# A change to a kernel

A Trainium2 kernel in Tile. Each change is traced through the code before it is run; then its result is given, and at the end why.

## The inputs

The reference program's inputs, by name, type and shape:

~~~text
L0_attn_x: float32 [4, 512, 256]
L0_attn_W_K: float32 [16, 128, 256]
L0_attn_W_Q: float32 [16, 128, 256]
L0_attn_W_V: float32 [16, 128, 256]
L0_attn_W_O: float32 [256, 2048]
L0_ffn_down_w: float32 [256, 128]
L0_ffn_down_b: float32 [128]
L0_ffn_up_w: float32 [128, 256]
L0_ffn_up_b: float32 [256]
L0_ffn_router_w: float32 [256, 8]
L0_ffn_router_b: float32 [8]
L0_ffn_shared_w1: float32 [128, 128]
L0_ffn_shared_b1: float32 [128]
L0_ffn_shared_w2: float32 [128, 128]
L0_ffn_shared_b2: float32 [128]
L0_ffn_core_w: float32 [256, 256]
L0_ffn_core_b: float32 [256]
L0_ffn_e0_w1: float32 [128, 128]
L0_ffn_e0_b1: float32 [128]
L0_ffn_e0_w2: float32 [128, 128]
L0_ffn_e0_b2: float32 [128]
L0_ffn_e1_w1: float32 [128, 256]
L0_ffn_e1_b1: float32 [256]
L0_ffn_e1_w2: float32 [256, 128]
L0_ffn_e1_b2: float32 [128]
L0_ffn_e2_w1: float32 [128, 384]
L0_ffn_e2_b1: float32 [384]
L0_ffn_e2_w2: float32 [384, 128]
L0_ffn_e2_b2: float32 [128]
L0_ffn_e3_w1: float32 [128, 512]
L0_ffn_e3_b1: float32 [512]
L0_ffn_e3_w2: float32 [512, 128]
L0_ffn_e3_b2: float32 [128]
L0_ffn_e4_w1: float32 [128, 128]
L0_ffn_e4_b1: float32 [128]
L0_ffn_e4_w2: float32 [128, 128]
L0_ffn_e4_b2: float32 [128]
L0_ffn_e5_w1: float32 [128, 256]
L0_ffn_e5_b1: float32 [256]
L0_ffn_e5_w2: float32 [256, 128]
L0_ffn_e5_b2: float32 [128]
L0_ffn_e6_w1: float32 [128, 384]
L0_ffn_e6_b1: float32 [384]
L0_ffn_e6_w2: float32 [384, 128]
L0_ffn_e6_b2: float32 [128]
L0_ffn_e7_w1: float32 [128, 512]
L0_ffn_e7_b1: float32 [512]
L0_ffn_e7_w2: float32 [512, 128]
L0_ffn_e7_b2: float32 [128]
L0_c: float32 [4, 256]
L0_wmod: float32 [256, 1536]
~~~

## The kernel

This version passes the check below. Parts that the changes do not touch are left out, as marked.

~~~python
from contextlib import ExitStack
import numpy as np
import concourse.bass as bass
import concourse.tile as tile
from concourse import mybir
from concourse.bass import ts
from concourse.masks import make_causal_mask, make_identity
from concourse._compat import with_exitstack
F32 = mybir.dt.float32
F32R = mybir.dt.float32r
AF = mybir.ActivationFunctionType
ALU = mybir.AluOpType
AX = mybir.AxisListType
PSUM = bass.MemoryType.PSUM
P = 128
B, S, D = 4, 512, 256
H, DH = 16, 128
NT = S // P
DC = D // P
HG = 4
NG = H // HG
L = 128
HID = (128, 256, 384, 512, 128, 256, 384, 512)
E = len(HID)
NCH = sum(HID) // P
COST_LAMBDA = 1e-07
LN_EPS = 1e-05
SCALE = 1.0 / DH**0.5
MASKED = -1e10
BIG = 3e38
ORDER = (3, 2, 0, 6, 4, 5, 1, 7)
WHOLE = (1, 3, 6, 8, 11, 13, 16, 18)
PARTED = tuple(i for i in range(NCH) if i not in WHOLE)
PLACE = tuple(sum(HID[:e]) // P + c for e in ORDER for c in range(HID[e] // P))
def runs(blocks):
    out = []
    for x in blocks:
        if out and x == sum(out[-1]):
            out[-1][1] += 1
        else:
            out.append([x, 1])
    return out
N1, N2 = 0, NCH
UNITS = {
# ... lines 45 to 49 left out
    "whole": ([N2 + PLACE[i] for i in WHOLE], False),
    "shared": ([2 * NCH, 2 * NCH + 1], True),
    "up": ([2 * NCH + 2, 2 * NCH + 3], False),
    "core": (list(range(2 * NCH + 4, 2 * NCH + 8)), True),
    "down": ([2 * NCH + 8, 2 * NCH + 9], True),
}
C_B1, C_B2, C_DOWN = 0, NCH + 1, NCH + 1 + E + 1
C_END = C_DOWN + 1
R_ROUTER, R_COST, R_DESC = 2 * D, 2 * D + E, 2 * D + 2 * E
R_END = R_DESC + E
E_AT = (256, 0, 384, 768)
E_STEP = 384
E_END = 1280
R = 32
NB = P // R
PAIR_AT = (0, 4, 7, 9)
PAIRS = 10
X = PAIRS * R
X_LAST = PAIR_AT[NT - 1] * R
LAST_USE = {f"second{u}": PARTED[4 * u + 3] for u in range(len(PARTED) // 4)}
LAG = 3
FFN_LAG = 3
FFN_OUT = 6
FFN_CORE = (19, 20)
BEFORE3 = 4
EARLY = 2
TO_PART = tuple(u for u, (_, in_parts) in UNITS.items() if in_parts)
PART_AT = (7, 9, 11, 20, 22, 24, 26, 36, 38, 40, 42)
LATE_UNITS = (
    ("first3", "wu", 0),
    ("second2", "aTh", 2),
    ("first4", "wu", 4),
    ("core", "wu", 4),
    ("shared", "T", 5),
    ("up", "vf", 6),
)
@with_exitstack
def adaln_attention_moe_kernel(
    ctx: ExitStack,
    tc: tile.TileContext,
    x: bass.AP,
# ... lines 91 to 100 left out
):
    nc = tc.nc
    const = ctx.enter_context(tc.tile_pool(name="const", bufs=1))
    work = ctx.enter_context(tc.tile_pool(name="work", bufs=2))
    small = ctx.enter_context(tc.tile_pool(name="small", bufs=2))
    psum = ctx.enter_context(tc.tile_pool(name="psum", bufs=2, space=PSUM))
    dram = ctx.enter_context(tc.tile_pool(name="dram", bufs=1, space=bass.MemoryType.DRAM))
    def mm3(o, w, m, start: bool, stop: bool):
        (wh, wl), (mh, ml) = w, m
        nc.tensor.matmul(o, lhsT=wl, rhs=mh, start=start, stop=False)
        nc.tensor.matmul(o, lhsT=wh, rhs=ml, start=False, stop=False)
        nc.tensor.matmul(o, lhsT=wh, rhs=mh, start=False, stop=stop)
    def f32(a: bass.AP) -> bass.AP:
        return a.bitcast(F32)
    def rest(eng, lo, full, hi):
        return eng.tensor_tensor(lo, full, f32(hi), ALU.subtract)
    ctx.enter_context(tc.manual_schedule(engines={mybir.EngineType.PE}))
    xs = []
    for b in range(B):
        xs.append(const.tile([P, NT, D], F32, tag=f"x{b}", name=f"x{b}"))
    def load_x(b: int, pieces: int = 1):
        n = NT // pieces
        for i in range(pieces):
            r0 = b * S + i * n * P
            nc.sync.dma_start(
                xs[b][:, i * n : (i + 1) * n, :],
                x[r0 : r0 + n * P, :].rearrange("(t p) d -> p t d", p=P),
            )
    load_x(0, 2)
    cT = const.tile([P, DC, B], F32, tag="cT", name="cT")
    nc.sync.dma_start(cT, c_t.rearrange("(c p) b -> p c b", p=P))
    wm = {}
    def load_wm(n: int):
        for c in range(DC):
            tag = ("zh", "zl")[c]
            wm[n, c] = work.tile([P, 512], F32, tag=tag, name=f"wmod_{n}_{c}", bufs=3)
            nc.sync.dma_start(wm[n, c], wmod[ts(c, P), ts(n, 512)])
    def load_runs(to: bass.AP, src: list):
        at = 0
        for a in src:
            nc.sync.dma_start(to[:, at : at + a.shape[-1]], a)
            at += a.shape[-1]
    def load_unit(src, nm: str, early: bool = False):
        st = work.tile([P, 512], F32, tag="stage", name=f"st_{nm}")
        nc.sync.dma_start(st, src)
        u = const.tile([P, 2, 512], F32R, tag="wu", name=nm, bufs=10)
        hi, lo = u[:, 0], u[:, 1]
        if early:
            nc.scalar.copy(hi, st)
        else:
            nc.gpsimd.tensor_scalar(hi, st, 1.0, 1.0, ALU.mult, ALU.mult)
        rest(nc.gpsimd, lo, st, hi)
        return hi, lo
    def part(u, at: int, n: int):
        return u[0][:, at : at + n], u[1][:, at : at + n]
# ... lines 156 to 160 left out
    gb1 = const.tile([P, NCH], F32, tag="gb1", name="gb1")
    parts_d: dict[str, bass.AP] = {}
    wf_t: dict[str, bass.AP] = {}
    def wf_runs(u: str):
        return [wf[:, at * P : (at + n) * P] for at, n in runs(UNITS[u][0])]
    staged: dict[str, bass.AP] = {}
    def stage_wf(u: str):
        n = len(UNITS[u][0]) * P
        staged[u] = work.tile([P, 512], F32, tag="stage", name=f"st_wf_{u}")[:, :n]
        load_runs(staged[u], wf_runs(u))
    def part_wf(u: str):
        n = len(UNITS[u][0]) * P
        st = staged[u]
        d = parts_d[u] = dram.tile([P, 3, n], F32, tag=f"wfp_{u}", name=f"wfp_{u}")
        if u.startswith("second"):
            nc.sync.dma_start(d[:, 2, :], st)
        hi = work.tile([P, 512], F32R, tag="stage", name=f"hi_wf_{u}")[:, :n]
        nc.scalar.copy(hi, st)
        nc.sync.dma_start(d[:, 0, :], f32(hi))
        rest(nc.gpsimd, st.bitcast(F32R), st, hi)
        nc.sync.dma_start(d[:, 1, :], st)
    def load_wf(u: str, tag: str = "wu"):
        blocks, in_parts = UNITS[u]
        n = len(blocks) * P
        pool, bufs = (const, 10) if tag == "wu" else (work, 3 if tag == "vf" else 2)
        if not in_parts:
            wf_u[u] = pool.tile([P, n], F32, tag=tag, name=f"wf_{u}", bufs=bufs)
            load_runs(wf_u[u], wf_runs(u))
            return
        t = wf_t[u] = pool.tile([P, 2, 512], F32, tag=tag, name=f"wf_{u}", bufs=bufs)
        wf_u[u] = t[:, 0, :n].bitcast(F32R), t[:, 1, :n].bitcast(F32R)
        if u.startswith("second"):
            nc.sync.dma_start(t[:, 1, :n], parts_d[u][:, 2, :])
        else:
            load_parts(u)
    def load_parts(u: str):
        n = len(UNITS[u][0]) * P
        nc.sync.dma_start(wf_t[u][:, :, :n], parts_d[u][:, :2, :])
    sc_e = small.tile([P, DC, B], F32, bufs=1, tag="silu_e", name="sc_e")
# ... lines 200 to 202 left out
    sc = small.tile([P, DC, B], F32, bufs=1, tag="silu", name="sc")
    nc.vector.tensor_mul(sc, cT, sc_e)
    ct = const.tile([P, C_END], F32, tag="cols", name="cols")
# ... lines 206 to 217 left out
    rt = const.tile([P, R_END - R_ROUTER], F32, tag="rows", name="rows")
    nc.sync.dma_start(rt, rows[R_ROUTER:].partition_broadcast(P))
    router_w = const.tile([P, DC, 2 * E], F32, tag="router", name="router")
    nc.vector.memset(router_w, 0.0)
    nc.sync.dma_start(router_w[:, :, :E], router.rearrange("p (c n) -> p c n", n=E))
    minus_half = const.tile([P, NT], F32, tag="minus_half", name="minus_half")
    nc.gpsimd.memset(minus_half, -0.5)
    ident = const.tile([P, P], F32, tag="ident", name="ident")
    make_identity(nc, ident)
    mask = const.tile([P, NT, P], F32, tag="mask", name="mask")
# ... lines 228 to 230 left out
    def mod_w(c: int, f: int, n: int) -> bass.AP:
        return wm[f // 512, c][:, f % 512 : f % 512 + n]
    modT = const.tile([P, 8, B], F32, tag="modT", name="modT")
    def modulation(which: int):
        pt = psum.tile([P, 4, B], F32, tag="pj", name=f"pt_mod_{which}", bufs=3)
# ... lines 236 to 247 left out
    gates_d = dram.tile([B, 2, D], F32, tag="gates", name="gates_d")
    def make_gates():
        pm = psum.tile([B, 2, D], F32, tag="pj", name="pm", bufs=3)
# ... lines 251 to 259 left out
        g = work.tile([B, 2, D], F32, tag="kh", name="g_raw")
        nc.scalar.copy(g, pm)
        sgn = work.tile([B, 2, D], F32, tag="kl", name="g_sgn")
        nc.vector.tensor_scalar(sgn, g, 0.0, 2.0, ALU.is_ge, ALU.mult)
        mag = work.tile([B, 2, D], F32, tag="tmp", name="g_mag")
        nc.vector.tensor_scalar(mag, g, -1.0, None, ALU.mult)
        nc.vector.scalar_tensor_tensor(mag, mag, 0.25, g, op0=ALU.max, op1=ALU.max)
        gates = work.tile([B, 2, D], F32, tag="tmp", name="gates")
        nc.vector.scalar_tensor_tensor(gates, sgn, 1.0, mag, op0=ALU.subtract, op1=ALU.mult)
        nc.sync.dma_start(gates_d, gates)
    def gate_rows(b: int, which: int):
        t = const.tile([P, D], F32, tag=f"gate{b}", name=f"gate_{b}_{which}")
        nc.sync.dma_start(t, gates_d[b, which].partition_broadcast(P))
        return t
    def normed(b: int, which: int):
        st = small.tile([P, NT, 6], F32, tag="st", name=f"st_{b}_{which}")
        mv = small.tile([P, NT, 2], F32, tag="mv", name=f"mv_{b}_{which}")
        for t in range(NT):
            nc.vector.bn_stats(st[:, t, :], xs[b][:, t, :])
        for t in range(NT):
            nc.vector.bn_aggr(mv[:, t, :], st[:, t, :])
        rstd = small.tile([P, NT], F32, tag="rstd", name=f"rstd_{b}_{which}")
        nc.gpsimd.tensor_scalar(rstd, mv[:, :, 1], LN_EPS, 1.0, ALU.add, ALU.mult)
        nc.gpsimd.tensor_tensor(rstd, rstd, minus_half, ALU.pow)
        xn = work.tile([P, DC, NT, P], F32, tag="xn", name=f"xn_{b}_{which}", bufs=1)
        for t in range(NT):
            nc.vector.tensor_scalar(
                xn[:, :, t, :],
                xs[b][:, t, :].rearrange("p (c d) -> p c d", c=DC),
                mv[:, t, 0:1],
                rstd[:, t : t + 1],
                ALU.subtract,
                ALU.mult,
            )
        return xn
    recent: dict[str, mybir.Instruction] = {}
    xns: dict[tuple[int, int], bass.AP] = {}
    hT: dict[int, tuple] = {}
    h2T: dict[int, tuple] = {}
    def modulated(b: int, which: int):
        xn = xns[b, which]
        hi = const.tile([P, DC, S], F32R, tag=f"hTh{b}", name=f"hTh_{b}_{which}")
        lo = const.tile([P, DC, S], F32R, tag=f"hTl{b}", name=f"hTl_{b}_{which}")
        (h2T if which else hT)[b] = hi, lo
        first = not (b or which)
        whole = []
        for c in range(DC):
            ptr = psum.tile([P, S], F32, tag="pj", name=f"ptn_{b}_{which}_{c}", bufs=3)
            for t in range(NT):
                nc.tensor.transpose(ptr[:, ts(t, P)], xn[:, c, t, :], ident)
            scale = modT[:, 4 * which + 2 + c, b : b + 1]
            shift = modT[:, 4 * which + c, b : b + 1]
            if c and not first:
                nc.scalar.activation(ptr, ptr, AF.Identity, bias=shift, scale=scale)
            else:
                nc.vector.tensor_scalar(ptr, ptr, scale, shift, ALU.mult, ALU.add)
            whole.append(ptr)
            for d in (c,) if not first else range(DC) if c == DC - 1 else ():
                nc.scalar.copy(hi[:, d, :], whole[d])
                recent["norm"] = rest(nc.vector, lo[:, d, :], whole[d], hi[:, d, :]).ins
            yield
    gate_a: dict[int, bass.AP] = {}
    vs: dict[tuple[int, int], tuple] = {}
    def norm_batch(b: int, which: int):
        if which and b > 1:
            with tc.issue_after(recent["hidden"]):
                xns[b, which] = normed(b, which)
            return
        xns[b, which] = normed(b, which)
    def gate_attention(b: int):
        gate_a[b] = gate_rows(b, 0)
    def values(b: int, pr: int, u: int):
        hh, hl = hT[b]
        if u == 0:
            vs[b, pr] = (
                work.tile([P, NT - 1, 2 * DH], F32R, tag="vh", name=f"vh_{b}_{pr}", bufs=3),
                work.tile([P, NT - 1, 2 * DH], F32R, tag="vl", name=f"vl_{b}_{pr}", bufs=3),
                work.tile([P, 2 * DH], F32, tag="vf", name=f"vf_{b}_{pr}", bufs=3),
            )
        vh, vl, vf = vs[b, pr]
        pv = psum.tile([P, 2, 2 * DH], F32, tag="pj", name=f"pv_{b}_{pr}_{u}", bufs=3)
        for t in range(2):
            tok = ts(2 * u + t, P)
            for c in range(DC):
                mm3(
                    pv[:, t, :],
                    (hh[:, c, tok], hl[:, c, tok]),
                    part(wv_u[pr], c * 2 * DH, 2 * DH),
                    c == 0,
                    c == DC - 1,
                )
        n = 2 if u == 0 else 1
        s = slice(2 * u, 2 * u + n)
        nc.scalar.copy(vh[:, s, :], pv[:, :n, :])
        rest(nc.vector, vl[:, s, :], pv[:, :n, :], vh[:, s, :])
        if u:
            nc.scalar.copy(vf, pv[:, 1, :])
    def project(b: int, h: int, w: int):
        hh, hl = hT[b]
        nm = "qk"[w]
        pp = psum.tile([P, S], F32, tag="pj", name=f"p{nm}_{b}_{h}", bufs=3)
# ... lines 361 to 369 left out
        first = work.tile([P, P], F32, tag=f"{nm}f", name=f"{nm}f_{b}_{h}")
        hi = work.tile([P, S - f], F32R, tag=f"{nm}h", name=f"{nm}h_{b}_{h}")
        lo = work.tile([P, S - f], F32R, tag=f"{nm}l", name=f"{nm}l_{b}_{h}")
# ... lines 373 to 376 left out
    def weights(b: int, h: int, q, k):
        e = work.tile([P, E_END], F32, tag="e", name=f"e_{b}_{h}")
        nm = small.tile([P, NT], F32, tag="nmax", name=f"nmax_{b}_{h}", bufs=4)
        tot = small.tile([P, NT], F32, tag="tot", name=f"tot_{b}_{h}", bufs=4)
        inv = small.tile([P, NT], F32, tag="inv", name=f"inv_{b}_{h}", bufs=4)
        for t in range(NT):
            n = (t + 1) * P
            ps = psum.tile([P, S], F32, tag="sc", name=f"ps_{b}_{h}_{t}")
# ... lines 385 to 407 left out
    def turned(b: int, h: int, e):
        tb = work.tile([P, NB, X], F32, tag="T", name=f"T_{b}_{h}")
# ... lines 410 to 420 left out
        moved = dram.tile([NB, R, NB, X], F32, tag="moved", name=f"moved_{b}_{h}")
# ... lines 422 to 425 left out
        aT = work.tile([P, NB, X], F32, tag="aT", name=f"aT_{b}_{h}", bufs=3)
        nc.sync.dma_start(aT, moved.rearrange("i s a x -> (i s) a x"))
        return aT
    def parted(b: int, h: int, aT):
        hi = work.tile([P, NB, X_LAST], F32R, tag="aTh", name=f"aTh_{b}_{h}")
        full = aT[:, :, :X_LAST]
        nc.scalar.copy(hi, full)
        lo = full.bitcast(F32R)
        rest(nc.gpsimd, lo, full, hi)
        return hi, lo, aT[:, :, X_LAST:]
    def mixed(b: int, h: int, aT):
        hi, lo, last = aT
        vh, vl, vf = vs[b, h // 2]
        d = ts(h % 2, DH)
        pz = psum.tile([P, NB, NT, R], F32, tag="av", name=f"pz_{b}_{h}", bufs=1)
        for c in range(NT - 1):
            s = slice(PAIR_AT[c] * R, PAIR_AT[c + 1] * R)
            mm3(pz[:, :, c:, :], (vh[:, c, d], vl[:, c, d]), (hi[:, :, s], lo[:, :, s]), c == 0, False)
        nc.tensor.matmul(pz[:, :, NT - 1, :], lhsT=vf[:, d], rhs=last, start=False, stop=True)
        zh = work.tile([P, S], F32R, tag="zh", name=f"zh_{b}_{h}", bufs=3)
        zl = work.tile([P, S], F32R, tag="zl", name=f"zl_{b}_{h}", bufs=3)
        by_block = "p (t a r) -> p a t r"
        recent["z"] = nc.scalar.copy(zh.rearrange(by_block, a=NB, r=R), pz).ins
        rest(
            nc.vector,
            zl.rearrange(by_block, a=NB, r=R),
            pz,
            zh.rearrange(by_block, a=NB, r=R),
        )
        return zh, zl
    def pair(a: bass.AP) -> bass.AP:
        return a.unsqueeze(1).to_broadcast([P, 2, a.shape[-1]])
    outs: dict[tuple[int, int], list] = {}
    def project_out(b: int, h: int, z):
        g, j = h // HG, h % HG
        if j == 0:
            outs[b, g] = [
                psum.tile([P, 2, D], F32, tag=f"po{u}", name=f"po_{b}_{g}_{u}", bufs=1)
                for u in range(NT // 2)
            ]
        for u, po in enumerate(outs[b, g]):
            for t in range(2):
                tok = ts(2 * u + t, P)
                mm3(
                    po[:, t, :],
                    (z[0][:, tok], z[1][:, tok]),
                    part(wo_u[h // 2], (h % 2) * D, D),
                    j == 0 and t == 0,
                    j == HG - 1 and t == 1,
                )
            if j == HG - 1:
                tmp = work.tile([P, 2, D], F32, tag="tmp", name=f"tmp_{b}_{g}_{u}")
                nc.vector.tensor_tensor(tmp, po, pair(gate_a[b]), ALU.mult)
                xu = xs[b][:, 2 * u : 2 * u + 2, :]
                nc.gpsimd.tensor_tensor(xu, xu, tmp, ALU.add)
    routed: dict[int, bass.AP] = {}
    last_exps: dict[str, mybir.Instruction] = {}
    def route(b: int):
        n = S // R
        def each(a: bass.AP) -> bass.AP:
            return a.unsqueeze(2).to_broadcast([R, n, E])
        def row(a: bass.AP) -> bass.AP:
            return a.unsqueeze(1).to_broadcast([R, n, E])
        def t2(nm):
            return small.tile([P, n], F32, tag=f"r_{nm}", name=f"r_{nm}_{b}", bufs=1)[:R]
        pl = psum.tile([P, S], F32, tag="pj", name=f"pl_{b}", bufs=3)[:R]
        parts = [(c, a) for c in range(DC) for a in h2T[b]]
        for i, (c, a) in enumerate(parts):
            nc.tensor.matmul(
                pl, lhsT=rw[:, c], rhs=a[:, c, :], start=i == 0, stop=i == len(parts) - 1
            )
        lt = work.tile([P, S], F32, tag="stage", name=f"lt_{b}")[:R]
        nc.vector.transpose(lt, pl)
        lt3 = lt.rearrange("p (j e) -> p j e", e=R)
        lg = small.tile([P, n * E], F32, tag="r_lg", name=f"r_lg_{b}", bufs=1)[:R]
        lg = lg.rearrange("p (j e) -> p j e", e=E)
        nc.vector.tensor_tensor(lg, lt3[:, :, :E], lt3[:, :, E : 2 * E], ALU.add)
        ex, s, hot1, gt = (
            lt[:, i * n * E : (i + 1) * n * E].rearrange("p (j e) -> p j e", e=E) for i in range(4)
        )
        nc.vector.tensor_tensor(lg, lg, row(rbias[:R]), ALU.add)
        m, sm, f, g1, g2 = (t2(nm) for nm in ("m", "sm", "f", "g1", "g2"))
        desc = rt[:R, R_DESC - R_ROUTER : R_DESC - R_ROUTER + E]
        def top(hot):
            nc.vector.tensor_reduce(m, lg, AX.X, ALU.max)
            nc.vector.tensor_tensor(lg, lg, each(m), ALU.subtract)
            nc.vector.scalar_tensor_tensor(s, lg, 0.0, row(desc), op0=ALU.is_ge, op1=ALU.mult)
            nc.vector.tensor_reduce(f, s, AX.X, ALU.max)
            nc.vector.tensor_tensor(hot, s, each(f), ALU.is_equal)
        def exp(to, a, spare):
            if b == 0:
                last_exps["route"] = nc.scalar.activation(to, a, AF.Exp).ins
                return
            nc.scalar.activation(to, a, AF.Tanh, scale=0.5)
            nc.vector.tensor_scalar(spare, to, -1.0, 1.0, ALU.mult, ALU.add)
            nc.vector.reciprocal(spare, spare)
            nc.vector.scalar_tensor_tensor(to, to, 1.0, spare, op0=ALU.add, op1=ALU.mult)
        top(hot1)
        exp(ex, lg, gt)
        nc.vector.tensor_reduce(sm, ex, AX.X, ALU.add)
        nc.vector.reciprocal(sm, sm)
        nc.vector.scalar_tensor_tensor(lg, hot1, -BIG, lg, op0=ALU.mult, op1=ALU.add)
        top(gt)
        exp(g1, m, g2)
        nc.vector.scalar_tensor_tensor(g1, g1, 1.0, sm, op0=ALU.subtract, op1=ALU.mult)
        nc.scalar.activation(g1, g1, AF.Tanh, scale=-0.5)
        nc.vector.tensor_scalar(g2, g1, -0.5, 0.5, ALU.mult, ALU.add)
        nc.vector.tensor_scalar(g1, g1, 0.5, 0.5, ALU.mult, ALU.add)
        nc.vector.tensor_tensor(hot1, hot1, each(g1), ALU.mult)
        nc.vector.tensor_tensor(gt, gt, each(g2), ALU.mult)
        ge = s.rearrange("p j e -> p (j e)")
        nc.vector.tensor_tensor(
            ge.rearrange("p (e j) -> p j e", e=E), hot1, gt, ALU.add
        )
        turned_gt = ex.rearrange("p j e -> p (j e)")
        nc.vector.transpose(turned_gt, ge)
        gates_e = dram.tile([E, S], F32, tag=f"gates_e{b}", name=f"gates_e_{b}")
# ... lines 543 to 547 left out
    def w1(i: int):
        return part(wf_u[f"first{i // 4}"], (i % 4) * P, P) if i < NCH else part(
            wf_u["shared"], 0, P
        )
    def w2(i: int, b: int):
        if i == NCH:
            return part(wf_u["shared"], P, P)
        if i in WHOLE:
            return wf_u["whole"][:, ts(WHOLE.index(i), P)]
        k = PARTED.index(i)
        if b == 0:
            return wf_t[f"second{k // 4}"][:, 1, ts(k % 4, P)]
        return part(wf_u[f"second{k // 4}"], (k % 4) * P, P)
    idle = const.tile([P, E], F32, tag="idle", name="idle")
    cvec = const.tile([P, 1], F32, tag="cvec", name="cvec")
    def idle_output(e: int, mine: list[int]):
        pc = psum.tile([P, 1], F32, tag="pj", name=f"pc_{e}", bufs=3)
        for n, i in enumerate(mine):
            at = PLACE[i]
            nc.tensor.matmul(
                pc, lhsT=w2(i, 0), rhs=gb1[:, at : at + 1], start=n == 0, stop=n == len(mine) - 1
            )
        nc.vector.tensor_copy(idle[:, e : e + 1], pc)
    def constant():
        b2s = small.tile([P, 2], F32, tag="b2s", name="b2s", bufs=1)
        nc.vector.tensor_reduce(b2s[:, :1], ct[:, C_B2 : C_B2 + E], AX.X, ALU.add)
        nc.vector.scalar_tensor_tensor(
            b2s[:, :1], ct[:, C_B2 + E : C_B2 + E + 1], 0.1, b2s[:, :1], op0=ALU.mult, op1=ALU.add
        )
        nc.vector.tensor_reduce(b2s[:, 1:], idle, AX.X, ALU.add)
        nc.vector.tensor_tensor(cvec, b2s[:, :1], b2s[:, 1:], ALU.add)
    def output_bias():
        out_b = work.tile([P, 2, D], F32, tag="tmp", name="out_b")
        nc.sync.dma_start(
            out_b.rearrange("p k d -> p (k d)"), rows[:R_ROUTER].partition_broadcast(P)
        )
        obias = const.tile([P, D], F32, tag="mask", name="obias")
        nc.gpsimd.tensor_tensor(obias, out_b[:, 0, :], out_b[:, 1, :], ALU.add)
        return obias
    begun: dict[int, mybir.Instruction] = {}
    def before_chunks(b: int):
        hh, hl = h2T[b]
        pd = psum.tile([P, S], F32, tag="pj", name=f"pd_{b}", bufs=3)
        for c in range(DC):
            mm3(pd, part(wf_u["down"], c * L, L), (hh[:, c, :], hl[:, c, :]), c == 0, c == DC - 1)
        with ExitStack() as after:
            for i in last_exps.values() if b == 0 else ():
                after.enter_context(tc.issue_after(i))
            nc.scalar.activation(pd, pd, AF.Gelu, bias=ct[:, C_DOWN : C_DOWN + 1])
        ghh = work.tile([P, S], F32R, tag="vh", name=f"ghh_{b}", bufs=3)
        ghl = work.tile([P, S], F32R, tag="vl", name=f"ghl_{b}", bufs=3)
        nc.vector.tensor_copy(ghh, pd)
        begun[b] = rest(nc.vector, ghl, pd, ghh).ins
        return ghh, ghl
    prepared: dict[int, tuple] = {}
    HALVES = (slice(0, S // 2), slice(S // 2, S))
    class Mixture:
        def __init__(self, b: int):
            self.b = b
            self.hidden_in = prepared[b]
            self.oacc = work.tile([P, S], F32, tag="kh", name=f"oacc_{b}")
            self.gx = [
                work.tile([P, DC, S], F32R, tag="aT", name=f"gx{k}_{b}", bufs=3) for k in "hl"
# ... lines 611 to 624 left out
        def first(self, k: int, at: int):
            b = self.b
            e, c, n = self.order[k]
            if e < E and c == 0:
                self.spreads[e] = work.tile(
                    [P, S], F32, tag="spread", name=f"spread_{b}_{e}", bufs=2
                )
                nc.sync.dma_start(self.spreads[e], routed[b][e].partition_broadcast(P))
            third = b and at % 3 == 2
            ph = psum.tile(
                [P, S], F32, tag="av" if third else "sc", name=f"ph_{b}_{k}", bufs=1 if third else 2
            )
            mm3(ph, w1(k), self.hidden_in, True, True)
            bias = b1[:, NCH:] if e == E else b1[:, PLACE[k] : PLACE[k] + 1]
            if k in WHOLE or (not b and k < NCH):
                tag = "aTh" if b and WHOLE.index(k) % 3 == 2 else "qh"
                if not b:
                    tag = ("qh", "e")[k % 2]
                hid = work.tile([P, S], F32, tag=tag, name=f"hid_{b}_{k}")
                recent["hidden"] = nc.scalar.activation(
                    hid, ph, AF.Gelu, bias=bias
                ).ins
                return k, hid
            hid = work.tile([P, S], F32, tag="e", name=f"hid_{b}_{k}")
            nc.scalar.activation(hid, ph, AF.Gelu, bias=bias)
            self.parted += 1
            tag = "v" if self.parted % 4 == 3 else "z"
            ah = work.tile([P, S], F32R, tag=f"{tag}h", name=f"ah_{b}_{k}", bufs=3)
            al = work.tile([P, S], F32R, tag=f"{tag}l", name=f"al_{b}_{k}", bufs=3)
            if e == E:
                nc.scalar.activation(ah, hid, AF.Copy, scale=0.1)
                nc.vector.scalar_tensor_tensor(
                    al, hid, 0.1, f32(ah), op0=ALU.mult, op1=ALU.subtract
                )
            else:
                recent["hidden"] = nc.scalar.copy(ah, hid).ins
                recent["parted"] = rest(nc.vector, al, hid, ah).ins
            return k, (ah, al)
        def second(self, k: int, act, s: slice = slice(0, S)):
            b = self.b
            e, c, n = self.order[k]
            if c == 0:
                mine = (b or self.place[e] > 3) and s.start == 0
                self.accs[e, s.start] = psum.tile(
                    [P, s.stop - s.start],
                    F32,
                    tag=f"po{self.place[e] % 2}" if mine else "pj",
                    name=f"acc_{b}_{e}_{s.start}",
                    bufs=1 if mine else 3,
                )
            acc = self.accs[e, s.start]
            if k in WHOLE or (not b and k < NCH):
                nc.tensor.matmul(acc, lhsT=w2(k, b), rhs=act[:, s], start=c == 0, stop=c == n - 1)
            else:
                mm3(acc, w2(k, b), [a[:, s] for a in act], c == 0, c == n - 1)
            if c == n - 1:
                if b == 0 and e < E:
                    idle_output(e, list(range(k - n + 1, k + 1)))
                    for u in [u for u, at in LAST_USE.items() if k - n < at <= k]:
                        load_parts(u)
                self.expert(e, s)
        def expert(self, e: int, s: slice):
            b, acc, oacc = self.b, self.accs[e, s.start], self.oacc
            if e == E:
                if s.start == 0:
                    self.oF = work.tile([P, S], F32, tag="kl", name=f"oF_{b}")
                nc.vector.scalar_tensor_tensor(
                    self.oF[:, s], acc, cvec, oacc[:, s], op0=ALU.add, op1=ALU.add
                )
                return
            to = oacc
            if e != self.start:
                to = work.tile([P, S], F32, tag="kl", name=f"part_{b}_{e}")
            nc.vector.scalar_tensor_tensor(
                to, acc, idle[:, e : e + 1], self.spreads[e], op0=ALU.subtract, op1=ALU.mult
            )
            if e != self.start:
                recent["added"] = nc.gpsimd.tensor_tensor(oacc, oacc, to, ALU.add).ins
        def gelu_inputs(self):
            hh, hl = h2T[self.b]
            gxh, gxl = self.gx
            hF = work.tile([P, DC, S], F32, tag="T", name=f"h2F_{self.b}")
            for c in range(DC):
                nc.gpsimd.tensor_tensor(hF[:, c, :], f32(hh[:, c, :]), f32(hl[:, c, :]), ALU.add)
                nc.scalar.activation(hF[:, c, :], hF[:, c, :], AF.Gelu)
                nc.gpsimd.tensor_scalar(gxh[:, c, :], hF[:, c, :], 1.0, 1.0, ALU.mult, ALU.mult)
                rest(nc.gpsimd, gxl[:, c, :], hF[:, c, :], gxh[:, c, :])
        def gate_bias(self, obias):
            b = self.b
            self.gate = gate_rows(b, 1)
            gbias = work.tile([P, D], F32, tag="vf", name=f"gbias_{b}", bufs=3)
            nc.gpsimd.tensor_tensor(gbias, obias, self.gate, ALU.mult)
            for u in range(NT // 2):
                xu = xs[b][:, 2 * u : 2 * u + 2, :]
                nc.gpsimd.tensor_tensor(xu, xu, pair(gbias), ALU.add)
        def core(self, u: int):
            py = psum.tile([P, 2, D], F32, tag="pj", name=f"py_{self.b}_{u}", bufs=3)
            self.pys.append(py)
            gxh, gxl = self.gx
            for t in range(2):
                tok = ts(2 * u + t, P)
                for c in range(DC):
                    mm3(
                        py[:, t, :],
                        (gxh[:, c, tok], gxl[:, c, tok]),
                        part(wf_u["core"], c * D, D),
                        c == 0 and t == 0,
                        False,
                    )
        def outputs(self, us=range(NT // 2)):
            b = self.b
            for u in us:
                py = self.pys[u]
                y = work.tile([P, 2, D], F32, tag="tmp", name=f"y_{b}_{u}")
                xu = xs[b][:, 2 * u : 2 * u + 2, :]
                r0 = b * S + 2 * u * P
                for t in range(2):
                    tok = ts(2 * u + t, P)
                    nc.tensor.matmul(
                        py[:, t, :], lhsT=self.oF[:, tok], rhs=wf_u["up"], start=False, stop=t == 1
                    )
                if b < B - 1:
                    nc.vector.tensor_tensor(y, py, pair(self.gate), ALU.mult)
                    nc.gpsimd.tensor_tensor(y, y, xu, ALU.add)
                    nc.sync.dma_start(
                        out[r0 : r0 + 2 * P, :].rearrange("(t p) d -> p t d", p=P), y
                    )
                else:
                    for t in range(2):
                        nc.vector.tensor_tensor(y[:, t, :], py[:, t, :], self.gate, ALU.mult)
                        eng = nc.vector if u else nc.gpsimd
                        eng.tensor_tensor(y[:, t, :], y[:, t, :], xu[:, t, :], ALU.add)
                        nc.sync.dma_start(out[r0 + t * P : r0 + (t + 1) * P, :], y[:, t, :])
    def all_ffn():
        going = []
        at = 0
        before = None
        for b in range(B):
            m = Mixture(b)
            for k in range(NCH + 1):
                begun = m.first(k, at)
                if len(going) == FFN_LAG:
                    mm, done_k, act = going.pop(0)
                    halves = mm.b == B - 1 and mm.order[done_k][0] == mm.last
                    for s in HALVES if halves else (slice(0, S),):
                        mm.second(done_k, act, s)
                going.append((m, *begun))
                at += 1
                if k == FFN_OUT and before:
                    before.outputs()
                if k == 10:
                    with tc.issue_after(recent["added"]):
                        m.gelu_inputs()
                if at == NCH + FFN_LAG:
                    constant()
                if b == 0 and k == 12:
                    obias = output_bias()
                if k == (3 if b else 14):
                    with tc.issue_after(recent["added"]):
                        m.gate_bias(obias)
                if b + 1 < B:
                    if k == 16:
                        prepared[b + 1] = before_chunks(b + 1)
                    if k in FFN_CORE:
                        m.core(len(m.pys))
                yield
            before = m
        m.core(0)
        *others, (_, *args) = going
        for _, *a in others:
            m.second(*a)
        m.core(1)
        for s in HALVES:
            m.second(*args, s)
        m.outputs()
        yield
    with tc.manual_schedule(engines={mybir.EngineType.DVE, mybir.EngineType.Activation}):
        norm_batch(0, 0)
    modulation(0)
    with tc.manual_schedule(engines={mybir.EngineType.DVE, mybir.EngineType.Activation}):
        for _ in modulated(0, 0):
            pass
    order = [
        (b, h) for g in range(NG) for b in range(B) for h in range(g * HG, (g + 1) * HG)
    ]
    N = len(order)
    waiting = []
    done = []
    begun_norms = []
    def modulate(b: int, which: int):
        m = modulated(b, which)
        next(m)
        begun_norms.append(m)
    def end_norm():
        for m in begun_norms:
            next(m)
        begun_norms.clear()
    def finish(n: int, b: int, h: int, z):
        project_out(b, h, z)
        if h == H - 1:
            later.setdefault(n + 1, []).append((norm_batch, b, 1))
            later.setdefault(n + 3 + (b > 1) + (BEFORE3 - 1) * (b > 2), []).append((modulate, b, 1))
            later.setdefault(n + 4 + (b > 1) + (BEFORE3 - 1) * (b > 2), []).append((route, b))
    def part_one(k: int):
        b, h, aT = waiting[k]
        waiting[k] = b, h, parted(b, h, aT)
    b, h = order[0]
    q, k = project(b, h, 0), project(b, h, 1)
    values(b, h // 2, 0)
    ctx.enter_context(tc.issue_after(recent["norm"]))
    rw = const.tile([P, DC, R], F32R, tag="rw", name="rw")
    nc.vector.tensor_copy(rw[:, :, :E], router_w[:, :, :E])
    rest(nc.vector, rw[:, :, E : 2 * E], router_w[:, :, :E], rw[:, :, :E])
    nc.vector.tensor_copy(rw[:, :, 2 * E : 3 * E], router_w[:, :, E:])
    nc.vector.tensor_copy(rw[:, :, 3 * E :], router_w[:, :, E:])
    rbias = const.tile([P, E], F32, tag="rbias", name="rbias")
    nc.vector.tensor_tensor(rbias, rt[:, :E], rt[:, E : 2 * E], ALU.subtract)
    later[1] = [(make_gates,)]
    for b in range(B):
        later[2 + b] = [(gate_attention, b)]
    later[2 + B] = [(modulation, 1)]
    for n, (b, h) in enumerate(order):
        scores = weights(b, h, q, k)
        nb, nh = order[n + 1] if n + 1 < N else (None, None)
        next(scores)
        _, least, *_ = next(scores)
# ... lines 851 to 875 left out
        e, _, exp, by_sum = next(scores)
        if len(waiting) > 1:
            part_one(-2)
        if h % 2 == 0:
# ... lines 880 to 885 left out
        if done:
            finish(n, *done.pop())
        if len(waiting) == LAG:
            db, dh, aT = waiting.pop(0)
            done.append((db, dh, mixed(db, dh, aT)))
        with ExitStack() as after:
            if nb is None:
                after.enter_context(tc.issue_after(begun[0]))
            waiting.append((b, h, turned(b, h, e)))
        with tc.issue_after(by_sum):
            if b == B - 1 and h + HG < H:
                wqk_u[h + HG] = load_unit(wqk[h + HG], f"wqk{h + HG}")
                if h % 2 == 0:
                    wv_u[(h + HG) // 2] = load_unit(wv[(h + HG) // 2], f"wv{(h + HG) // 2}")
            if b == 0 and h >= HG and h % 2 == 0:
                wo_u[h // 2] = load_unit(wo[h // 2], f"wo{h // 2}")
            if b == B - 1 and h + HG >= H:
                for u in (
                    ("down", "first0"),
                    ("whole", "second0"),
                    ("first1",),
                    ("first2", "second1"),
                )[h + HG - H]:
                    load_wf(u)
    steps = all_ffn()
    for _ in range(EARLY):
        next(steps)
    with tc.issue_after(recent["z"]):
        part_one(-2)
    n = N
    going = True
    while going:
        for f, *args in later.pop(n, ()):
            f(*args)
        if done:
            finish(n, *done.pop())
        end_norm()
        if waiting:
            db, dh, aT = waiting.pop(0)
            done.append((db, dh, mixed(db, dh, aT)))
        if n == N:
            with tc.issue_after(recent["z"]):
                part_one(-1)
        for u, tag, at in LATE_UNITS:
            if at == n - N:
                with tc.issue_after(by_sum):
                    load_wf(u, tag)
        for _ in range(2 if n - N <= LAG else 3):
            going = next(steps, True) is None
        n += 1
def kernel(**inputs):
    import concourse.bacc as _bacc
    from concourse.bass_utils import run_bass_kernel_spmd as _run
    a = {k.removeprefix("L0_"): np.asarray(v) for k, v in inputs.items()}
    def chunked(w):
        return w.reshape(-1, P, w.shape[1]).transpose(1, 0, 2).reshape(P, -1)
    def heads(w):
        return w.reshape(H, DH, DC, P).transpose(0, 3, 2, 1)
# ... lines 944 to 988 left out
    arrays, args = {}, []
    for name, v in packed.items():
        v = np.ascontiguousarray(v)
        arrays[f"in_{name}"] = v
        args.append(
            nc.dram_tensor(
# ... lines 995 to 997 left out
    args.append(nc.dram_tensor("out_0", (B * S, D), F32, kind="ExternalOutput").ap())
# ... lines 999 to 1003 left out
~~~

## The check

Each version is built for the chip and then run in the instruction-level simulator with its race detector on. The run must end, and the outputs must be finite and agree with the reference within bounds. A version can fail by a data race, a semaphore race, a deadlock, NaN or inf, wrong values, a read of memory that it has not written, or a refusal by the build. The simulator fills memory that was never written with NaN and refuses most reads of bytes that still belong to an earlier tile. Tile gives a tile its slot at its first write; tiles of one tag take their slots in the order in which the code first writes them, while other ready work may be reordered; a deadlock over slots is found when the kernel is built. The race detector takes semaphore waits and drains, with what follows from them, as order. Queue order serves between TensorE's matmuls and transposes, except in the row-tile case below; on another engine it does not order a compute instruction's write after an earlier compute instruction's read, whatever the distance. It also counts as data races, when nothing orders them, two engines on one PSUM bank and 32-partition quadrant, reads included; two matmuls from different row tiles of one tiling mode into one bank and quadrant; and two Pool instructions in which different Q7 cores both read or both write the same 16 partitions, the cores being counted from each operand's start partition. A wait on an engine's compute instruction covers its earlier compute instructions. Most reads of SBUF or PSUM bytes last written under another tensor's name are refused, padding included.

## Change 1, to the kernel above

~~~diff
--- before.py
+++ after.py
@@ -70,7 +70,7 @@
 LAG = 3
 FFN_LAG = 3
 FFN_OUT = 6
-FFN_CORE = (19, 20)
+FFN_CORE = (4, 5)
 BEFORE3 = 4
 EARLY = 2
 TO_PART = tuple(u for u, (_, in_parts) in UNITS.items() if in_parts)
@@ -276,12 +276,16 @@
         mv = small.tile([P, NT, 2], F32, tag="mv", name=f"mv_{b}_{which}")
         for t in range(NT):
             nc.vector.bn_stats(st[:, t, :], xs[b][:, t, :])
+            if t % 2:
+                yield
         for t in range(NT):
             nc.vector.bn_aggr(mv[:, t, :], st[:, t, :])
         rstd = small.tile([P, NT], F32, tag="rstd", name=f"rstd_{b}_{which}")
         nc.gpsimd.tensor_scalar(rstd, mv[:, :, 1], LN_EPS, 1.0, ALU.add, ALU.mult)
         nc.gpsimd.tensor_tensor(rstd, rstd, minus_half, ALU.pow)
-        xn = work.tile([P, DC, NT, P], F32, tag="xn", name=f"xn_{b}_{which}", bufs=1)
+        for _ in range(3):
+            yield
+        xn = xns[b, which] = work.tile([P, DC, NT, P], F32, tag="xn", name=f"xn_{b}_{which}", bufs=1)
         for t in range(NT):
             nc.vector.tensor_scalar(
                 xn[:, :, t, :],
@@ -291,7 +295,8 @@
                 ALU.subtract,
                 ALU.mult,
             )
-        return xn
+            if t % 2:
+                yield
     recent: dict[str, mybir.Instruction] = {}
     xns: dict[tuple[int, int], bass.AP] = {}
     hT: dict[int, tuple] = {}
@@ -303,29 +308,47 @@
         (h2T if which else hT)[b] = hi, lo
         first = not (b or which)
         whole = []
-        for c in range(DC):
+        def turn(c: int):
             ptr = psum.tile([P, S], F32, tag="pj", name=f"ptn_{b}_{which}_{c}", bufs=3)
             for t in range(NT):
                 nc.tensor.transpose(ptr[:, ts(t, P)], xn[:, c, t, :], ident)
+            whole.append(ptr)
+        def scaled(c: int):
+            ptr = whole[c]
             scale = modT[:, 4 * which + 2 + c, b : b + 1]
             shift = modT[:, 4 * which + c, b : b + 1]
             if c and not first:
                 nc.scalar.activation(ptr, ptr, AF.Identity, bias=shift, scale=scale)
             else:
                 nc.vector.tensor_scalar(ptr, ptr, scale, shift, ALU.mult, ALU.add)
-            whole.append(ptr)
+        def parts(c: int):
+            nc.scalar.copy(hi[:, c, :], whole[c])
+            recent["norm"] = rest(nc.vector, lo[:, c, :], whole[c], hi[:, c, :]).ins
+        if which and b:
+            turn(0)
+            yield
+            scaled(0)
+            turn(1)
+            yield
+            parts(0)
+            scaled(1)
+            yield
+            parts(1)
+            yield
+            return
+        for c in range(DC):
+            turn(c)
+            scaled(c)
             for d in (c,) if not first else range(DC) if c == DC - 1 else ():
-                nc.scalar.copy(hi[:, d, :], whole[d])
-                recent["norm"] = rest(nc.vector, lo[:, d, :], whole[d], hi[:, d, :]).ins
+                parts(d)
             yield
     gate_a: dict[int, bass.AP] = {}
     vs: dict[tuple[int, int], tuple] = {}
+    def all_of(f, *args):
+        for _ in f(*args):
+            pass
     def norm_batch(b: int, which: int):
-        if which and b > 1:
-            with tc.issue_after(recent["hidden"]):
-                xns[b, which] = normed(b, which)
-            return
-        xns[b, which] = normed(b, which)
+        all_of(normed, b, which)
     def gate_attention(b: int):
         gate_a[b] = gate_rows(b, 0)
     def values(b: int, pr: int, u: int):
@@ -494,9 +517,11 @@
             nc.tensor.matmul(
                 pl, lhsT=rw[:, c], rhs=a[:, c, :], start=i == 0, stop=i == len(parts) - 1
             )
+        yield
         lt = work.tile([P, S], F32, tag="stage", name=f"lt_{b}")[:R]
         nc.vector.transpose(lt, pl)
         lt3 = lt.rearrange("p (j e) -> p j e", e=R)
+        yield
         lg = small.tile([P, n * E], F32, tag="r_lg", name=f"r_lg_{b}", bufs=1)[:R]
         lg = lg.rearrange("p (j e) -> p j e", e=E)
         nc.vector.tensor_tensor(lg, lt3[:, :, :E], lt3[:, :, E : 2 * E], ALU.add)
@@ -504,11 +529,13 @@
             lt[:, i * n * E : (i + 1) * n * E].rearrange("p (j e) -> p j e", e=E) for i in range(4)
         )
         nc.vector.tensor_tensor(lg, lg, row(rbias[:R]), ALU.add)
+        yield
         m, sm, f, g1, g2 = (t2(nm) for nm in ("m", "sm", "f", "g1", "g2"))
         desc = rt[:R, R_DESC - R_ROUTER : R_DESC - R_ROUTER + E]
         def top(hot):
             nc.vector.tensor_reduce(m, lg, AX.X, ALU.max)
             nc.vector.tensor_tensor(lg, lg, each(m), ALU.subtract)
+            yield
             nc.vector.scalar_tensor_tensor(s, lg, 0.0, row(desc), op0=ALU.is_ge, op1=ALU.mult)
             nc.vector.tensor_reduce(f, s, AX.X, ALU.max)
             nc.vector.tensor_tensor(hot, s, each(f), ALU.is_equal)
@@ -517,22 +544,30 @@
                 last_exps["route"] = nc.scalar.activation(to, a, AF.Exp).ins
                 return
             nc.scalar.activation(to, a, AF.Tanh, scale=0.5)
+            yield
             nc.vector.tensor_scalar(spare, to, -1.0, 1.0, ALU.mult, ALU.add)
             nc.vector.reciprocal(spare, spare)
             nc.vector.scalar_tensor_tensor(to, to, 1.0, spare, op0=ALU.add, op1=ALU.mult)
-        top(hot1)
-        exp(ex, lg, gt)
+        yield from top(hot1)
+        yield
+        yield from exp(ex, lg, gt)
+        yield
         nc.vector.tensor_reduce(sm, ex, AX.X, ALU.add)
         nc.vector.reciprocal(sm, sm)
         nc.vector.scalar_tensor_tensor(lg, hot1, -BIG, lg, op0=ALU.mult, op1=ALU.add)
-        top(gt)
-        exp(g1, m, g2)
+        yield
+        yield from top(gt)
+        yield
+        yield from exp(g1, m, g2)
         nc.vector.scalar_tensor_tensor(g1, g1, 1.0, sm, op0=ALU.subtract, op1=ALU.mult)
+        yield
         nc.scalar.activation(g1, g1, AF.Tanh, scale=-0.5)
+        yield
         nc.vector.tensor_scalar(g2, g1, -0.5, 0.5, ALU.mult, ALU.add)
         nc.vector.tensor_scalar(g1, g1, 0.5, 0.5, ALU.mult, ALU.add)
         nc.vector.tensor_tensor(hot1, hot1, each(g1), ALU.mult)
         nc.vector.tensor_tensor(gt, gt, each(g2), ALU.mult)
+        yield
         ge = s.rearrange("p j e -> p (j e)")
         nc.vector.tensor_tensor(
             ge.rearrange("p (e j) -> p j e", e=E), hot1, gt, ALU.add
@@ -585,6 +620,12 @@
         nc.gpsimd.tensor_tensor(obias, out_b[:, 0, :], out_b[:, 1, :], ALU.add)
         return obias
     begun: dict[int, mybir.Instruction] = {}
+    beside: list = []
+    def next_piece():
+        while beside:
+            if next(beside[0], True) is None:
+                return
+            beside.pop(0)
     def before_chunks(b: int):
         hh, hl = h2T[b]
         pd = psum.tile([P, S], F32, tag="pj", name=f"pd_{b}", bufs=3)
@@ -641,12 +682,15 @@
                 if not b:
                     tag = ("qh", "e")[k % 2]
                 hid = work.tile([P, S], F32, tag=tag, name=f"hid_{b}_{k}")
-                recent["hidden"] = nc.scalar.activation(
-                    hid, ph, AF.Gelu, bias=bias
-                ).ins
+                nc.scalar.activation(hid, ph, AF.Gelu, bias=bias)
                 return k, hid
             hid = work.tile([P, S], F32, tag="e", name=f"hid_{b}_{k}")
             nc.scalar.activation(hid, ph, AF.Gelu, bias=bias)
+            return k, hid
+        def parts(self, k: int, hid):
+            b, e = self.b, self.order[k][0]
+            if k in WHOLE or (not b and k < NCH):
+                return k, hid
             self.parted += 1
             tag = "v" if self.parted % 4 == 3 else "z"
             ah = work.tile([P, S], F32R, tag=f"{tag}h", name=f"ah_{b}_{k}", bufs=3)
@@ -657,8 +701,8 @@
                     al, hid, 0.1, f32(ah), op0=ALU.mult, op1=ALU.subtract
                 )
             else:
-                recent["hidden"] = nc.scalar.copy(ah, hid).ins
-                recent["parted"] = rest(nc.vector, al, hid, ah).ins
+                nc.scalar.copy(ah, hid)
+                rest(nc.vector, al, hid, ah)
             return k, (ah, al)
         def second(self, k: int, act, s: slice = slice(0, S)):
             b = self.b
@@ -702,13 +746,17 @@
                 recent["added"] = nc.gpsimd.tensor_tensor(oacc, oacc, to, ALU.add).ins
         def gelu_inputs(self):
             hh, hl = h2T[self.b]
+            self.hF = work.tile([P, DC, S], F32, tag="T", name=f"h2F_{self.b}")
+            for c in range(DC):
+                nc.gpsimd.tensor_tensor(
+                    self.hF[:, c, :], f32(hh[:, c, :]), f32(hl[:, c, :]), ALU.add
+                )
+        def gelu_parts(self, c: int):
             gxh, gxl = self.gx
-            hF = work.tile([P, DC, S], F32, tag="T", name=f"h2F_{self.b}")
-            for c in range(DC):
-                nc.gpsimd.tensor_tensor(hF[:, c, :], f32(hh[:, c, :]), f32(hl[:, c, :]), ALU.add)
-                nc.scalar.activation(hF[:, c, :], hF[:, c, :], AF.Gelu)
-                nc.gpsimd.tensor_scalar(gxh[:, c, :], hF[:, c, :], 1.0, 1.0, ALU.mult, ALU.mult)
-                rest(nc.gpsimd, gxl[:, c, :], hF[:, c, :], gxh[:, c, :])
+            hF = self.hF[:, c, :]
+            nc.scalar.activation(hF, hF, AF.Gelu)
+            nc.gpsimd.tensor_scalar(gxh[:, c, :], hF, 1.0, 1.0, ALU.mult, ALU.mult)
+            rest(nc.gpsimd, gxl[:, c, :], hF, gxh[:, c, :])
         def gate_bias(self, obias):
             b = self.b
             self.gate = gate_rows(b, 1)
@@ -768,13 +816,19 @@
                     halves = mm.b == B - 1 and mm.order[done_k][0] == mm.last
                     for s in HALVES if halves else (slice(0, S),):
                         mm.second(done_k, act, s)
-                going.append((m, *begun))
+                going.append((m, *m.parts(*begun)))
+                for _ in range(2 if k in WHOLE or not b else 1):
+                    next_piece()
                 at += 1
+                if before and k in FFN_CORE:
+                    before.core(len(before.pys))
                 if k == FFN_OUT and before:
                     before.outputs()
-                if k == 10:
+                if k == 9:
                     with tc.issue_after(recent["added"]):
                         m.gelu_inputs()
+                if k in (11, 12):
+                    m.gelu_parts(k - 11)
                 if at == NCH + FFN_LAG:
                     constant()
                 if b == 0 and k == 12:
@@ -785,8 +839,6 @@
                 if b + 1 < B:
                     if k == 16:
                         prepared[b + 1] = before_chunks(b + 1)
-                    if k in FFN_CORE:
-                        m.core(len(m.pys))
                 yield
             before = m
         m.core(0)
@@ -821,10 +873,17 @@
         begun_norms.clear()
     def finish(n: int, b: int, h: int, z):
         project_out(b, h, z)
-        if h == H - 1:
+        if h < H - 1:
+            return
+        if b < 2:
             later.setdefault(n + 1, []).append((norm_batch, b, 1))
-            later.setdefault(n + 3 + (b > 1) + (BEFORE3 - 1) * (b > 2), []).append((modulate, b, 1))
-            later.setdefault(n + 4 + (b > 1) + (BEFORE3 - 1) * (b > 2), []).append((route, b))
+        if b == 0:
+            later.setdefault(n + 3, []).append((modulate, b, 1))
+            later.setdefault(n + 4, []).append((all_of, route, b))
+        else:
+            if b > 1:
+                beside.append(normed(b, 1))
+            beside.extend((modulated(b, 1), route(b)))
     def part_one(k: int):
         b, h, aT = waiting[k]
         waiting[k] = b, h, parted(b, h, aT)
@@ -907,6 +966,9 @@
                     ("first2", "second1"),
                 )[h + HG - H]:
                     load_wf(u)
+    ctx.enter_context(
+        tc.manual_schedule(engines={mybir.EngineType.DVE, mybir.EngineType.Activation})
+    )
     steps = all_ffn()
     for _ in range(EARLY):
         next(steps)
@@ -920,12 +982,12 @@
         if done:
             finish(n, *done.pop())
         end_norm()
+        if n == N + 1:
+            with tc.issue_after(recent["z"]):
+                part_one(-1)
         if waiting:
             db, dh, aT = waiting.pop(0)
             done.append((db, dh, mixed(db, dh, aT)))
-        if n == N:
-            with tc.issue_after(recent["z"]):
-                part_one(-1)
         for u, tag, at in LATE_UNITS:
             if at == n - N:
                 with tc.issue_after(by_sum):
~~~

### Trace

1. The diff, hunk by hunk.
 - `FFN_CORE` goes from (19, 20) to (4, 5).
 - `normed` becomes a generator with yields. It stores `xns[b, which]` itself (tag `xn`, bufs 1).
 - `modulated` is split into `turn`, `scaled` and `parts`, with a four-yield path for `which and b` (tag `pj`, PSUM, bufs 3). `all_of` is added and `norm_batch` loses its `issue_after`.
 - `route` becomes a generator (`pj`, `stage`, the `r_*` tags).
 - `beside` and `next_piece` are new.
 - `Mixture.first` is split, with its second half in `parts` (tags `e`, `zh`/`zl`, `vh`/`vl`).
 - `gelu_inputs` is split, with `gelu_parts` new (tags `T`, `aT`). It starts at k 9 instead of 10.
 - `all_ffn` calls `next_piece`. The core matmuls move to the next batch as `before.core`.
 - `finish` queues batches 1 to 3 on `beside`.
 - DVE and Activation come under `manual_schedule` for the tail.
 - `part_one(-1)` moves from n = N to n = N + 1.

2. `normed` yields. Two come in the stats loop (t = 1, 3), three after `rstd`, and two in the `xn` loop, 7 in all. `xns[b, which]` is assigned before the `xn` loop, and `modulated` evaluates `xn = xns[b, which]` at its own first `next`, after `normed` is exhausted in the `beside` list. For `norm_batch`, `all_of` drains it. Names are set before use; closed.

3. `modulated` for b = 0 or `which` = 0 keeps one yield per c, so `next(m)` in `modulate` and again in `end_norm` still match it. For `which and b` there are 4 yields: `turn(0)`; `scaled(0)` with `turn(1)`; `parts(0)` with `scaled(1)`; `parts(1)`. Each `ptr` is therefore held from its `turn` to its `parts`. Both are live together in the second piece.

4. `route` yields for b > 0. After the matmuls 1, after `lt` 2, after `rbias` 3, inside `top` 4, then 5, inside `exp` 6, then 7, after `lg` 8, `top` 9, then 10, `exp` 11, after `g1` 12, after Tanh 13, after the `gt` product 14. The rest runs with the next generator's first piece. The `pl` tile (`pj`) is read by the transpose one piece later. For b = 0, `all_of` drains it.

5. Filling of `beside`. An item n is appended to `waiting` at n, popped at n + 3 and finished at n + 4. Head 15 of batch 1 is index 55, finished at 59; batch 2 is index 59, finished at 63. Batch 3 is index 63: `mixed` runs at n = 66 and `finish` at 67, before the steps k = 8, 9. The list is mod1 (4), route1 (14), normed2 (7), mod2 (4), route2 (14), normed3 (7), mod3 (4), route3 (14).

6. Piece numbers. mod1 is 1 to 4, route1 5 to 18, normed2 19 to 25, mod2 26 to 29, route2 30 to 43, normed3 44 to 50, mod3 51 to 54, route3 55 to 68. `range(2 if k in WHOLE or not b else 1)` gives batch 0 two per step: 21 steps, pieces 1 to 42. Batch 1: k0 43; k1 44, 45; k2 46; k3 47, 48; k4 49; k5 50; k6 51, 52; k7 53; k8 54, 55; and so on.

7. Are the products ready in time? `before_chunks(1)` at k = 16 of batch 0 needs mod1, done at k = 1. `before_chunks(2)` in batch 1 needs mod2, done at k = 14 of batch 0. route1 ends with piece 19 (k = 9 of batch 0), route2 with piece 44 (k = 1 of batch 1), route3 with piece 69 (k = 18 of batch 1). Each is before its `Mixture` reads `routed[b]`; closed.

8. Is `recent["added"]` set at k = 9 of batch 0? The second expert in `ORDER` covers chunks 4 to 6, and `second(6)` runs at k = 9, ahead of `gelu_inputs`. `Mixture.__init__` is partly left out; if `start` is the first in `ORDER`, the key exists.

9. `part_one(-1)` at N + 1: `waiting` is then items 62 and 63, so index -1 is 63, parted before its `mixed` at n = 66. Tag `aTh` has two slots; item 61's is released by `mixed` at n = 64, and "second2" is loaded at n = 66 after it. Closed.

10. `hid_0_20` takes tag `e` while chunks 17 and 19 hold both slots. Does the Activation order lock? The release is `second(17)` on PE, behind `ph_20` but not waiting on `hid_0_20`. The Activation queue only waits; closed.

11. PSUM tag `pj` in batch 0, with three slots. At k = 12 the place-3 accumulator and mod2's `turn(0)` (piece 26) are live. At k = 13 `pc` is third. It is copied out and `expert` reads the accumulator, both in DVE order before piece 27, so `turn(1)` gets a slot. `pc` at k = 14 and `pl` follow releases already issued. Closed.

12. PSUM tag `pj` in batch 1. At k = 4 `before.core(len(before.pys))` writes `py_0_0`, and at k = 5 `py_0_1`. Both stay open until `before.outputs()` at `k == FFN_OUT`, which is 6: its "up" matmuls accumulate into `py` and DVE then reads it. That is two of three slots.

13. The order inside step k = 6 is `m.first`, `mm.second`, `m.parts`, then the `next_piece` loop, then `before.outputs()`. Since 6 is in `WHOLE`, two pieces run. Piece 51 finds normed3 exhausted, pops it and runs mod3's `turn(0)`: third slot. Piece 52 issues `scaled(0)` and then `turn(1)`: a fourth `pj` tile, before `outputs`.

14. Can a slot come free for `turn(1)`? `py_0_0` and `py_0_1` need the "up" matmuls, which come after `turn(1)` on PE. PE is under `tc.manual_schedule(engines={mybir.EngineType.PE})` for the whole kernel, so those matmuls cannot pass the transposes. `turn(0)`'s tile needs `parts(0)`, in piece 53 at k = 7. Its `nc.scalar.copy` stands on Activation behind the Gelu of `first(7)`, whose `ph` matmuls are also behind `turn(1)` on PE. Its `rest` stands on DVE behind the reads in `outputs`. All three routes return to PE waiting in `turn(1)`.

15. Could the accumulators matter or relieve it? In batch 1 `mine` is true for `s.start == 0`, so they use `po0`/`po1`. `pj` has just these four tiles, and earlier ones (`pc`, `pl`, `pd_1`) already have their readers issued. The count stays four in three slots, and the cycle does not depend on timing.

16. Remaining places. `gx` (`aT`, bufs 3) is now held to k = 5 of the next batch, and the next pair is first written from k = 11, so there is room. `hF` in `T` is released at k = 12. Tag `kl` holds `oF` from k = 2 to 6 of the next batch, with the next `part` at k = 9. None of these closes a cycle.

17. Weighing: no race, unwritten read or illegal operand turned up. The certain fault is the PSUM slot cycle at k = 6 of batch 1: `turn(1)` of batch 3 waits for a `pj` slot that only later work on the same PE order can free. It should be met while the kernel is built, since slots are assigned there. The forecast is a deadlock.

Verdict before the run: it deadlocks (chance of passing: 4 in 100).

### Result

The version deadlocked.

~~~text
DeadlockException: Deadlock detected!
Tile ptn_3_1_1_9096 (needed by I-9097, InstMatmult from kernel.py::314) is waiting for a slot of tag 'pj' of pool 'psum' (bufs=3); all of that tag's slots are held by ptn_3_1_0_9090, py_0_0_9039, py_0_1_9067.
Tile spread_1_6_9132 (needed by I-9133, InstDMACopy from kernel.py::673) is waiting for a slot of tag 'spread' of pool 'work' (bufs=2); all of that tag's slots are held by spread_1_0_9113, spread_1_2_9023.
If the tiles on a line above must be live at the same time, raise bufs= for their tag or give some of them another tag.
  line 1061, in kernel: with tile.TileContext(nc, schedule_with_timeline_sim=True) as tc:
~~~

## Trying a fix

Steps 12 to 14 found it. The message's holders of the three `pj` slots, ptn_3_1_0, py_0_0 and py_0_1, are those of step 13, and ptn_3_1_1 is its fourth tile. A repair must issue `before.outputs()` ahead of the pieces at k = 6; the wait of spread_1_6 is only a consequence.

~~~diff
--- before.py
+++ after.py
@@ -818,4 +818,6 @@
                         mm.second(done_k, act, s)
                 going.append((m, *m.parts(*begun)))
+                if k == FFN_OUT and before:
+                    before.outputs()
                 for _ in range(2 if k in WHOLE or not b else 1):
                     next_piece()
@@ -823,6 +825,4 @@
                 if before and k in FFN_CORE:
                     before.core(len(before.pys))
-                if k == FFN_OUT and before:
-                    before.outputs()
                 if k == 9:
                     with tc.issue_after(recent["added"]):
~~~

The "up" matmuls and the DVE reads of both `py` tiles now precede `turn(0)` and `turn(1)`, so `pj` needs only releases already issued. `oF` is complete from k = 2, and `outputs` needs nothing from the moved pieces. Pieces at k = 4 and 5 belong to `normed` and take no PSUM. Batches 2 and 3 have no pieces left. The remaining risk is a slot wait or race in later steps that this deadlock hid. Chance of passing: 85 in 100.

The patched version passed the check.

The run confirms that issuing `before.outputs()` ahead of the k = 6 pieces removes the build's deadlock, and that no hidden fault followed in the check; the patched version was not run on a chip. It cures the fault and keeps every part of the change. It gives up only the place of that step's two pieces ahead of the output work on PE and DVE. `FFN_OUT = 5` looks like another place to mend; no run tried it. The try's sentence that a repair must issue `before.outputs()` ahead of those pieces is too strict: by the code, writing `parts(0)` ahead of `turn(1)` would also put the needed release before the fourth tile.

## Why change 1 failed

The deciding rule is that slots of a tag are given in written order, and PE under `manual_schedule` keeps its written order, so a release written behind a waiting tile on PE cannot serve it. It comes from the check's text and the code.

The kernel before the change also held two `py` tiles (from k = 19 and 20), but its `modulated` finished each c before the next transposes, and batch 3's was begun only at n = 74, after the `outputs()` of k = 6 at n = 73.

On a chip. The build stops while the instructions are being ordered, so no program exists and nothing reaches a chip.

The trace in hindsight. Steps 12 to 15 decided it, and the result bears out step 14, that no release can pass `turn(1)`. Step 8 rested on the left-out `__init__` for `start`. The first result says nothing about races, since the build stopped first; the patched version shows that the rest of the change, with `before.outputs()` moved ahead of the pieces, meets the check.

To carry over. When straight-line code is cut into pieces interleaved with other work on an engine that keeps written order, count per tag the tiles live at each piece, and check that the release needed by each new tile does not itself wait, through an engine's order or a chain of dependences, for that tile's first write. A release written later is harmless where nothing makes it wait for the new tile, as in step 10.
